# A change to a kernel

A Trainium2 kernel in Tile for eight cores. Each change is traced through the code before it is run; then its result is given, and at the end why.

## The reference

~~~python
import numpy as np
import jax
import jax.numpy as jnp
def _softmax(x, axis=-1):
    return jax.nn.softmax(x, axis=axis)
def _gelu(x):
    return jax.nn.gelu(x, approximate=True)
def _silu(x):
    return jax.nn.silu(x)
def _sigmoid(x):
    return jax.nn.sigmoid(x)
def _layernorm(x, axis=-1, eps=1e-05):
    m = jnp.mean(x, axis=axis, keepdims=True)
    v = jnp.var(x, axis=axis, keepdims=True)
    return (x - m) / jnp.sqrt(v + eps)
def _scatter_add(tgt, idx, src, axis=0):
    return tgt.at[idx].add(src)
def _segment_sum(src, seg, n):
    return jax.ops.segment_sum(src, seg, n)
kernel_name = 'mk_adj_resnorm_d4_adj_r2_9e31ba'
def setup_float32(seed: int=0):
    np.random.seed(seed)
    _w = jnp.asarray
    def _rec_inputs():
        import jax
        import jax.numpy as jnp
        _gk = jax.random.key(0)
        x = -0.000929 + 1 * jax.random.normal(jax.random.fold_in(_gk, 1), (4096, 64), jnp.float32)
        _a = jax.random.bernoulli(jax.random.fold_in(_gk, 2), 0.00390625, (4096, 4096))
        _a = jnp.logical_or(_a, jnp.swapaxes(_a, -1, -2))
        _a = jnp.logical_or(_a, jnp.eye(4096, dtype=bool))
        _af = _a.astype(jnp.float32)
        adj = _af
        return (x, adj)
    x, adj = _rec_inputs()
    def _L0_gnn_setup():
        import jax, jax.numpy as jnp
        import numpy as np
        N = 8192
        F_IN = 64
        F_OUT = 64
        key = jax.random.key(0)
        k1, k2, k3 = jax.random.split(key, 3)
        x = jax.random.normal(k1, (N, F_IN), dtype=jnp.float32)
        adj = jax.random.randint(k2, (N, N), 0, 2).astype(jnp.float32)
        W = jax.random.normal(k3, (F_IN, F_OUT), dtype=jnp.float32) * (1.0 / np.sqrt(F_IN))
        b = jnp.zeros((F_OUT,), dtype=jnp.float32)
        return {'x': x, 'adj': adj, 'W': W, 'b': b}
    _L0_gnn_all = _L0_gnn_setup()
    _L0_gnn_in = {k: v for k, v in _L0_gnn_all.items() if k in ('W', 'b')}
    del _L0_gnn_all
    def _L1_gnn_setup():
        import jax, jax.numpy as jnp
        import numpy as np
        N = 2048
        F = 64
        H = 8
        D = 8
        key = jax.random.key(0)
        k1, k2, k3, k4, k5, k6 = jax.random.split(key, 6)
        X = jax.random.normal(k1, (N, F), dtype=jnp.float32)
        A = (jax.random.uniform(k2, (N, N)) < 0.01).astype(jnp.float32)
        A = jnp.maximum(A, jnp.eye(N, dtype=jnp.float32))
        lim_w = np.sqrt(6.0 / (F + H * D)).astype(np.float32)
        W = jax.random.uniform(k3, (F, H * D), minval=-lim_w, maxval=lim_w, dtype=jnp.float32)
        lim_a = np.sqrt(6.0 / (1 + H * D)).astype(np.float32)
        att_self = jax.random.uniform(k4, (H, D), minval=-lim_a, maxval=lim_a, dtype=jnp.float32)
        att_neigh = jax.random.uniform(k5, (H, D), minval=-lim_a, maxval=lim_a, dtype=jnp.float32)
        bias = jnp.zeros((H, D), dtype=jnp.float32)
        return {'X': X, 'A': A, 'W': W, 'att_self': att_self, 'att_neigh': att_neigh, 'bias': bias}
    _L1_gnn_all = _L1_gnn_setup()
    _L1_gnn_in = {k: v for k, v in _L1_gnn_all.items() if k in ('W', 'att_self', 'att_neigh', 'bias')}
    del _L1_gnn_all
    def _L2_gnn_setup():
        import jax, jax.numpy as jnp
        import numpy as np
        N = 4096
        F_IN = 64
        F_OUT = 64
        K = 4
        key = jax.random.key(0)
        k1, k2, k3 = jax.random.split(key, 3)
        x = jax.random.normal(k1, (N, F_IN), dtype=jnp.float32)
        L = jax.random.normal(k2, (N, N), dtype=jnp.float32) * (1.0 / np.sqrt(N))
        weight = jax.random.normal(k3, (K, F_IN, F_OUT), dtype=jnp.float32) * (1.0 / np.sqrt(F_IN))
        return {'x': x, 'L': L, 'weight': weight}
    _L2_gnn_all = _L2_gnn_setup()
    _L2_gnn_in = {k: v for k, v in _L2_gnn_all.items() if k in ('weight',)}
    del _L2_gnn_all
    def _L3_gnn_setup():
        import jax, jax.numpy as jnp
        import numpy as np
        F_CONST = 1.0
        B_CONST = 0.1
        R_CONST = 0.01
        N, DIM = (4096, 64)
        key = jax.random.key(0)
        k1, k2 = jax.random.split(key)
        x = jax.random.uniform(k1, (N, DIM), dtype=jnp.float32)
        A = jax.random.uniform(k2, (N, N), dtype=jnp.float32)
        return {'t': 0, 'x': x, 'A': A}
    _L3_gnn_all = _L3_gnn_setup()
    _L3_gnn_in = {k: v for k, v in _L3_gnn_all.items() if k in ()}
    del _L3_gnn_all
    return {'x': x, 'adj': adj, 'L0_gnn_W': _L0_gnn_in['W'], 'L0_gnn_b': _L0_gnn_in['b'], 'L1_gnn_W': _L1_gnn_in['W'], 'L1_gnn_att_self': _L1_gnn_in['att_self'], 'L1_gnn_att_neigh': _L1_gnn_in['att_neigh'], 'L1_gnn_bias': _L1_gnn_in['bias'], 'L2_gnn_weight': _L2_gnn_in['weight']}
def reference_float32(x, adj, L0_gnn_W, L0_gnn_b, L1_gnn_W, L1_gnn_att_self, L1_gnn_att_neigh, L1_gnn_bias, L2_gnn_weight):
    import jax
    import jax.numpy as jnp
    def _L0_gnn_ref(x, adj, W, b):
        import jax, jax.numpy as jnp
        import numpy as np
        N = 8192
        F_IN = 64
        F_OUT = 64
        deg = adj.sum(axis=0) + 1.0
        dinv = jnp.where(deg > 0, jax.lax.rsqrt(deg), 0.0)
        xw = x @ W
        z = dinv[:, None] * xw
        out = dinv[:, None] * (adj.T @ z + z) + b
        return jax.nn.relu(out)
    def _L1_gnn_ref(X, A, W, att_self, att_neigh, bias):
        import jax, jax.numpy as jnp
        import numpy as np
        N = 2048
        F = 64
        H = 8
        D = 8
        feats = (X @ W).reshape(-1, H, D)
        a_self = jnp.einsum('nhd,hd->nh', feats, att_self)
        a_neigh = jnp.einsum('nhd,hd->nh', feats, att_neigh)
        scores = a_self.T[:, :, None] + a_neigh.T[:, None, :]
        scores = jax.nn.leaky_relu(scores, negative_slope=0.2)
        scores = scores + (-10000000000.0 * (1.0 - A))[None, :, :]
        attn = jax.nn.softmax(scores, axis=-1)
        out = jnp.einsum('hij,jhd->ihd', attn, feats)
        out = out + bias[None, :, :]
        out = out.reshape(-1, H * D)
        return jax.nn.relu(out)
    def _L2_gnn_ref(x, L, weight):
        import jax, jax.numpy as jnp
        import numpy as np
        N = 4096
        F_IN = 64
        F_OUT = 64
        K = 4
        terms = [x, L @ x]
        for _ in range(2, K):
            terms.append(2.0 * (L @ terms[-1]) - terms[-2])
        feature = jnp.stack(terms, axis=0)
        return jnp.einsum('kni,kio->no', feature, weight)
    def _L3_gnn_ref(t, x, A):
        import jax, jax.numpy as jnp
        import numpy as np
        F_CONST = 1.0
        B_CONST = 0.1
        R_CONST = 0.01
        N, DIM = (4096, 64)
        Ax = A @ x
        outer = R_CONST * jnp.sum(x * Ax, axis=1, keepdims=True)
        return F_CONST - B_CONST * x - outer
    x = _layernorm(x + _L0_gnn_ref(x, adj, L0_gnn_W, L0_gnn_b), axis=-1)
    x = _layernorm(x + _L1_gnn_ref(x, adj, L1_gnn_W, L1_gnn_att_self, L1_gnn_att_neigh, L1_gnn_bias), axis=-1)
    x = _layernorm(x + _L2_gnn_ref(x, adj, L2_gnn_weight), axis=-1)
    x = _layernorm(x + _L3_gnn_ref(0, x, adj), axis=-1)
    return x
_drawn_inputs = setup_float32
def setup_float32(seed=0):
    import zlib
    import numpy as np
    out = dict(_drawn_inputs(seed))
    spreads = {'L0_gnn_b': (0.0, 0.1), 'L1_gnn_bias': (0.0, 0.1)}
    factors = {'L1_gnn_att_self': 9.302}
    for name, (base, spread) in spreads.items():
        noise = np.random.default_rng([zlib.crc32(name.encode()), seed]).standard_normal(out[name].shape)
        drawn = base * np.exp(spread * noise) if base else spread * noise
        out[name] = jnp.asarray(drawn.astype(out[name].dtype))
    for name, factor in factors.items():
        out[name] = (out[name] * factor).astype(out[name].dtype)
    return out
def setup_inputs():
    return {k: jnp.asarray(v).astype(jnp.bfloat16) for k, v in setup_float32(0).items()}
def reference(**inputs):
    out = reference_float32(**{k: v.astype(jnp.float32) for k, v in inputs.items()})
    return jax.tree.map(lambda v: v.astype(jnp.bfloat16), out)
~~~

## The kernel

This version passes the check below. Lines that stand in the diff are not repeated here, as marked.

~~~python
from concourse import mybir, bass
BF = mybir.dt.bfloat16
F32 = mybir.dt.float32
AF = mybir.ActivationFunctionType
# ... lines 5 to 21 stand in the diff
    with tc.sbuf_pool(name="big", bufs=1) as big, tc.sbuf_pool(name="small", bufs=1) as sm, \
         tc.sbuf_pool(name="work", bufs=3) as wk:
# ... lines 24 to 34 stand in the diff
        nc.scalar.dma_start(out=w1[:, 0:64], in_=ins["L1_gnn_W"][:, :])
        b0 = sm.tile([128, 64], BF, name="b0")
        nc.scalar.dma_start(out=b0[:], in_=ins["L0_gnn_b"][:].unsqueeze(0).to_broadcast((128, 64)))
        b1 = sm.tile([128, 64], BF, name="b1")
        nc.scalar.dma_start(out=b1[:], in_=ins["L1_gnn_bias"][:, :].rearrange("h d -> (h d)").unsqueeze(0).to_broadcast((128, 64)))
        asn = sm.tile([64, 2], BF, name="asn")
        nc.scalar.dma_start(out=asn[:, 0:1], in_=ins["L1_gnn_att_self"][:, :].rearrange("h d -> (h d)").unsqueeze(1))
        nc.scalar.dma_start(out=asn[:, 1:2], in_=ins["L1_gnn_att_neigh"][:, :].rearrange("h d -> (h d)").unsqueeze(1))
        w2 = sm.tile([128, 4, 64], BF, name="w2")
        for half in range(2):
            nc.scalar.dma_start(out=w2[64 * half:64 * half + 64, :, :], in_=ins["L2_gnn_weight"][:, :, :].rearrange("k i o -> i k o"))
        ident = sm.tile([128, 128], BF, name="ident")
        nc.vector.memset(ident[:], 1.0)
# ... lines 48 to 55 stand in the diff
        nc.gpsimd.affine_select(out=hm[:], in_=hm[:], pattern=[[8, 8]], compare_op=ALU.is_ge, fill=0.0, base=7, channel_multiplier=-1)
        asel = sm.tile([64, 16], BF, name="asel")
        nc.vector.tensor_tensor(out=asel[:, 0:8], in0=hm[:], in1=asn[:, 0:1].to_broadcast((64, 8)), op=ALU.mult)
        nc.vector.tensor_tensor(out=asel[:, 8:16], in0=hm[:], in1=asn[:, 1:2].to_broadcast((64, 8)), op=ALU.mult)
        wc01 = sm.tile([128, 64], BF, name="wc01")
        nc.vector.tensor_copy(out=wc01[0:64, :], in_=w2[0:64, 0, :])
# ... lines 62 to 78 stand in the diff
        def layernorm(name, xin, outs_):
            st = sm.tile([128, 4, 6], F32, name=name + "_st")
            mv = sm.tile([128, 4, 2], F32, name=name + "_mv")
            rs = sm.tile([128, 4], F32, name=name + "_rs")
            for t in range(4):
                nc.vector.bn_stats(out=st[:, t, :], in_=xin[:, t, :])
            for t in range(4):
                nc.vector.bn_aggr(out=mv[:, t, :], in_=st[:, t, :])
            nc.vector.tensor_scalar(out=rs[:], in0=mv[:, :, 1], scalar1=1e-5, scalar2=None, op0=ALU.add)
            nc.scalar.activation(out=rs[:], in_=rs[:], func=AF.Ln)
            nc.scalar.activation(out=rs[:], in_=rs[:], func=AF.Exp, scale=-0.5)
# ... lines 90 to 101 stand in the diff
                cc.wait_inc(s, inc, acquire=[o[:]])
            with tc.psum_pool(name="ps0", bufs=1) as ps0, tc.psum_pool(name="pst", bufs=5) as pst:
                pwt = ps0.tile([64, 64], BF, name="pwt")
                nc.tensor.transpose(pwt[:], w1[:, 0:64], ident[0:64, 0:64])
                wt = sm.tile([64, 64], BF, name="wt")
                nc.vector.tensor_copy(out=wt[:], in_=pwt[:])
# ... lines 108 to 114 stand in the diff
                xt0 = sm.tile([64, 512], BF, name="xt0")
                nc.vector.tensor_copy(out=xt0[:], in_=pxt[:])
                pxw = ps0.tile([128, 4, 64], F32, name="pxw")
# ... lines 118 to 168 stand in the diff
                pxt1 = ps0.tile([64, 512], BF, name="pwt")
                for t in range(4):
                    nc.tensor.transpose(pxt1[:, t * 128:(t + 1) * 128], x1b[:, t, :], ident[:])
                xt1 = sm.tile([64, 512], BF, name="xt1")
                nc.vector.tensor_copy(out=xt1[:], in_=pxt1[:])
                pf = ps0.tile([128, 4, 80], F32, name="pxw")
# ... lines 175 to 232 stand in the diff
                h1 = sm.tile([128, 4, 64], F32, name="h1")
                nc.vector.tensor_tensor(out=h1[:].rearrange("p t (h d) -> p t h d", d=8), in0=pov[:, :, :, 0:8], in1=rden[:].unsqueeze(3).to_broadcast((128, 4, 8, 8)), op=ALU.mult)
                nc.vector.tensor_tensor(out=h1[:], in0=h1[:], in1=b1[:].unsqueeze(1).to_broadcast((128, 4, 64)), op=ALU.add)
                nc.vector.scalar_tensor_tensor(out=h1[:], in0=h1[:], scalar=0.0, in1=x1f[:], op0=ALU.max, op1=ALU.add)
                x2f = sm.tile([128, 4, 64], F32, name="x2f")
                x2b = sm.tile([128, 4, 64], BF, name="x2b")
                layernorm("ln1", h1, [x2b, x2f])
            with tc.psum_pool(name="ps2", bufs=1) as ps2, tc.psum_pool(name="ps3", bufs=2) as ps3:
                def spmm(src):
                    pa = ps3.tile([128, 4, 64], F32, name="pa")
                    for t in range(4):
                        for jt in range(32):
                            R, tj = divmod(jt, 4)
                            nc.tensor.matmul(pa[:, t, :], lhsT=at[:, jt, t * 128:(t + 1) * 128], rhs=src[:, R, tj, :], start=jt == 0, stop=jt == 31)
                    return pa
                pout = ps2.tile([128, 4, 64], F32, name="pout")
                nc.tensor.matmul(pout[:].rearrange("p t f -> p (t f)"), lhsT=ident[:], rhs=zeros[:, 0:256], start=True, stop=False, skip_group_check=True)
                ag(xg[0], x2b)
                c01 = sm.tile([128, 4, 128], BF, name="c01")
                nc.vector.tensor_copy(out=c01[:, :, 0:64], in_=x2b[:])
                pa = spmm(xg[0])
                t1b = sm.tile([128, 4, 64], BF, name="t1b")
                nc.vector.tensor_copy(out=t1b[:], in_=pa[:])
                ag(xg[1], t1b)
                nc.vector.tensor_copy(out=c01[:, :, 64:128], in_=t1b[:])
                pc = ps2.tile([128, 512], BF, name="pc")
                for t in range(4):
                    nc.tensor.transpose(pc[:, t * 128:(t + 1) * 128], c01[:, t, :], ident[:])
                c01t = sm.tile([128, 512], BF, name="c01t")
                nc.scalar.copy(out=c01t[:], in_=pc[:])
                for t in range(4):
                    nc.tensor.matmul(pout[:, t, :], lhsT=c01t[:, t * 128:(t + 1) * 128], rhs=wc01[:], start=False, stop=False, skip_group_check=True)
                pa = spmm(xg[1])
                t2b = sm.tile([128, 4, 64], BF, name="t2b")
                nc.vector.scalar_tensor_tensor(out=t2b[:], in0=pa[:], scalar=2.0, in1=x2f[:], op0=ALU.mult, op1=ALU.subtract)
                ag(xg[2], t2b)
                pc2 = ps2.tile([64, 512], BF, name="pc2")
                for t in range(4):
                    nc.tensor.transpose(pc2[:, t * 128:(t + 1) * 128], t2b[:, t, :], ident[:])
                t2t = sm.tile([64, 512], BF, name="t2t")
                nc.scalar.copy(out=t2t[:], in_=pc2[:])
                for t in range(4):
                    nc.tensor.matmul(pout[:, t, :], lhsT=t2t[:, t * 128:(t + 1) * 128], rhs=w2[0:64, 2, :], start=False, stop=False, skip_group_check=True)
                pT = ps2.tile([128, 512], F32, name="pT")
                for q in range(16):
                    for u in range(2):
                        jt = 2 * q + u
                        R, tj = divmod(jt, 4)
                        nc.tensor.matmul(pT[64 * u:64 * u + 64, :], lhsT=xg[2][:, R, tj, :], rhs=at[:, jt, :], start=q == 0, stop=q == 15)
                t3t = sm.tile([128, 512], BF, name="t3t")
                nc.vector.tensor_copy(out=t3t[:, 0:256], in_=pT[:, 0:256])
                nc.scalar.copy(out=t3t[:, 256:512], in_=pT[:, 256:512])
                for t in range(4):
                    nc.tensor.matmul(pout[:, t, :], lhsT=t3t[:, t * 128:(t + 1) * 128], rhs=wc3[:], start=False, stop=True, skip_group_check=True)
                h2 = sm.tile([128, 4, 64], F32, name="h2")
                nc.vector.tensor_tensor(out=h2[:], in0=pout[:], in1=x2f[:], op=ALU.add)
# ... lines 289 to 298 stand in the diff
                nc.vector.tensor_reduce(out=outer[:], in_=pr[:], axis=AX.X, op=ALU.add)
# ... lines 300 to 304 stand in the diff
~~~

## The check

Each version is built for the chip and then run in the instruction-level simulator with its race detector on. The run must end, and the outputs must be finite and agree with the reference within bounds. A version can fail by a data race, a semaphore race, a deadlock, NaN or inf, wrong values, a read of memory that it has not written, or a refusal by the build. The simulator fills memory that was never written with NaN and refuses most reads of bytes that still belong to an earlier tile. Tile gives a tile its slot at its first write; tiles of one tag take their slots in the order in which the code first writes them, while other ready work may be reordered; a deadlock over slots is found when the kernel is built.

## Change 1, to the kernel above

~~~diff
--- before.py
+++ after.py
@@ -5,17 +5,11 @@
 ALU = mybir.AluOpType
 AX = mybir.AxisListType
 CORES = [list(range(8))]
-NACT = 3
-ACT_HEADS = list(range(8 - NACT, 8))
-DVE_HEADS = list(range(0, 8 - NACT))
-ND = len(DVE_HEADS)
-PV = 72
-PD = 9 * NACT
-PW = PV + PD + 8
+NACT_JT = 24
 RCL = 1.0e13
 def input_shard_spec():
     c = ("core_a", "core_b", "hbm")
-    return {"x": (c, None), "adj": (c, None)}
+    return {"x": (c, None)}
 def kernel(tc, ins, outs):
     nc = tc.nc
     x, adj, out = ins["x"], ins["adj"], outs[0]
@@ -24,11 +18,20 @@
         nc.scalar.preload_act_table_set("natural_log_exp_and_others")
         a_n = big.tile([128, 4, 4096], BF, name="a_n")
         at = big.tile([128, 32, 512], BF, name="at")
-        adjv = adj[:, :].rearrange("(p t) j -> p t j", t=4)
+        ac = big.tile([128, 32, 512], BF, name="ac")
+        pid = nc.sync.partition_id()
+        gpid = nc.gpsimd.partition_id()
+        adjc = adj[:, bass.ds(pid * 512, 512)].rearrange("(r p t) j -> p r t j", p=128, t=4)
+        adjr = adj[bass.ds(pid * 512, 512), :].rearrange("(p t) j -> p t j", t=4)
+        adjg = adj[bass.ds(gpid * 512, 512), :].rearrange("(p t) j -> p t j", t=4)
         xb0 = sm.tile([128, 4, 64], BF, name="xb0")
         nc.scalar.dma_start(out=xb0[:], in_=x[:, :].rearrange("(p t) f -> p t f", t=4))
         for R in range(8):
-            nc.sync.dma_start(out=a_n[:, :, R * 512:(R + 1) * 512], in_=adjv[:, :, R * 512:(R + 1) * 512])
+            nc.sync.dma_start(out=ac[:, 4 * R:4 * R + 4, :], in_=adjc[:, R, :, :])
+        def load_rows(eng, src, R):
+            eng.dma_start(out=a_n[:, :, R * 512:(R + 1) * 512], in_=src[:, :, R * 512:(R + 1) * 512])
+        for R in range(2):
+            load_rows(nc.sync, adjr, R)
         w0 = sm.tile([64, 64], BF, name="w0")
         nc.scalar.dma_start(out=w0[:], in_=ins["L0_gnn_W"][:, :])
         w1 = sm.tile([64, 80], BF, name="w1")
@@ -48,8 +51,10 @@
         nc.gpsimd.affine_select(out=ident[:], in_=ident[:], pattern=[[-1, 128]], compare_op=ALU.is_equal, fill=0.0, base=0, channel_multiplier=1)
         ones = sm.tile([128, 1], BF, name="ones")
         nc.vector.memset(ones[:], 1.0)
-        zeros = sm.tile([128, 288], BF, name="zeros")
+        zeros = sm.tile([128, 512], BF, name="zeros")
         nc.vector.memset(zeros[:], 0.0)
+        sel = sm.tile([128, 4, 9], BF, name="sel")
+        nc.vector.tensor_copy(out=sel[:], in_=ident[:].rearrange("p (q e) -> p q e", q=4)[:, :, 0:9])
         hm = sm.tile([64, 8], F32, name="hm")
         nc.vector.memset(hm[:], 1.0)
         nc.gpsimd.affine_select(out=hm[:], in_=hm[:], pattern=[[-8, 8]], compare_op=ALU.is_ge, fill=0.0, base=0, channel_multiplier=1)
@@ -62,17 +67,16 @@
         nc.vector.tensor_tensor(out=wc01[64:128, :], in0=w2[64:128, 1, :], in1=w2[64:128, 3, :], op=ALU.subtract)
         wc3 = sm.tile([128, 64], BF, name="wc3")
         nc.vector.tensor_scalar(out=wc3[:], in0=w2[:, 3, :], scalar1=2.0, scalar2=None, op0=ALU.mult)
-        wrep = sm.tile([64, ND, 128], BF, name="wrep")
+        wrep = sm.tile([64, 8, 128], BF, name="wrep")
         xwf = sm.tile([128, 4, 64], F32, name="xwf")
         deg = sm.tile([128, 4], F32, name="deg")
         dinv = sm.tile([128, 4], F32, name="dinv")
-        degp = sm.tile([128, 8, 4], F32, name="degp")
-        degr = sm.tile([128, 8, 4], F32, name="degr")
-        part = sm.tile([128, 8, 256], BF, name="part")
-        partr = sm.tile([128, 8, 256], BF, name="partr")
-        xg = [sm.tile([128, 8, 4, 64], BF, name=f"xg{i}") for i in range(5)]
-        gat = sm.tile([128, 8, 4, PW], BF, name="gat")
-        pay = sm.tile([128, 4, PW], BF, name="pay")
+        xg = [sm.tile([128, 8, 4, 64], BF, name=f"xg{i}") for i in range(3)]
+        gth = sm.tile([128, 8, 4, 8], BF, name="gth")
+        gv = sm.tile([128, 8, 4, 72], BF, name="gv")
+        gd = sm.tile([128, 32, 72], BF, name="gd")
+        payv = sm.tile([128, 4, 72], BF, name="payv")
+        payt = sm.tile([128, 4, 8], BF, name="payt")
         def col(jt):
             R, t = divmod(jt, 4)
             return slice(R * 512 + t, (R + 1) * 512, 4)
@@ -90,12 +94,8 @@
             for o in outs_:
                 for t in range(4):
                     nc.vector.tensor_scalar(out=o[:, t, :], in0=xin[:, t, :], scalar1=mv[:, t, 0:1], scalar2=rs[:, t:t + 1], op0=ALU.subtract, op1=ALU.mult)
-        with tc.collective(replica_groups=CORES, shared_outs=[degr[:], partr[:], gat[:]] + [g[:] for g in xg], sems=8) as cc:
+        with tc.collective(replica_groups=CORES, shared_outs=[gth[:], gv[:]] + [g[:] for g in xg], sems=8) as cc:
             sems = list(cc.sems)
-            def a2a(o, i):
-                s = sems.pop()
-                inc = cc.remote_dma_broadcast_einops(o[:], i[:], remote_sem=s, rearrange="R P S F -> S P R F")
-                cc.wait_inc(s, inc, acquire=[o[:]])
             def ag(o, i):
                 s = sems.pop()
                 inc = cc.remote_dma_broadcast_einops(o[:], i[:], remote_sem=s, repeat="R P T F -> S P R T F")
@@ -108,7 +108,7 @@
                 pwa = ps0.tile([64, 16], F32, name="pxw")
                 nc.tensor.matmul(pwa[:], lhsT=wt[:], rhs=asel[:], start=True, stop=True)
                 nc.vector.tensor_copy(out=w1[:, 64:80], in_=pwa[:])
-                nc.vector.tensor_copy(out=wrep[:], in_=w1[:, 64:64 + ND].unsqueeze(2).to_broadcast((64, ND, 128)))
+                nc.vector.tensor_copy(out=wrep[:], in_=w1[:, 64:72].unsqueeze(2).to_broadcast((64, 8, 128)))
                 pxt = ps0.tile([64, 512], BF, name="pwt")
                 for t in range(4):
                     nc.tensor.transpose(pxt[:, t * 128:(t + 1) * 128], xb0[:, t, :], ident[:])
@@ -118,51 +118,49 @@
                 for t in range(4):
                     nc.tensor.matmul(pxw[:, t, :], lhsT=xt0[:, t * 128:(t + 1) * 128], rhs=w0[:], start=True, stop=True)
                 nc.vector.tensor_copy(out=xwf[:], in_=pxw[:])
-                pdeg = ps0.tile([128, 32], F32, name="pdeg")
-                for j2 in range(16):
-                    pt = pst.tile([128, 2, 512], BF, name="pt")
-                    for u in range(2):
-                        jt = 2 * j2 + u
-                        for t in range(4):
-                            nc.tensor.transpose(pt[:, u, t * 128:(t + 1) * 128], a_n[:, t, col(jt)], ident[:])
-                        for t in range(4):
-                            nc.tensor.matmul(pdeg[:, jt:jt + 1], lhsT=a_n[:, t, col(jt)], rhs=ones[:], start=t == 0, stop=t == 3)
-                    if j2 % 2 == 0:
-                        nc.vector.tensor_copy(out=at[:, 2 * j2:2 * j2 + 2, :], in_=pt[:])
-                    else:
-                        nc.scalar.copy(out=at[:, 2 * j2:2 * j2 + 2, :], in_=pt[:])
-                nc.vector.tensor_copy(out=degp[:], in_=pdeg[:].rearrange("p (r t) -> p r t", t=4))
-                a2a(degr, degp)
-                nc.vector.tensor_reduce(out=deg[:], in_=degr[:].rearrange("p r t -> p t r"), axis=AX.X, op=ALU.add)
+                pdeg = ps0.tile([128, 4], F32, name="pdeg")
+                nc.tensor.matmul(pdeg[:], lhsT=ident[:], rhs=zeros[:, 0:4], start=True, stop=False, skip_group_check=True)
+                for it in range(32):
+                    for t in range(4):
+                        nc.tensor.matmul(pdeg[:, t:t + 1], lhsT=ac[:, it, t::4], rhs=ones[:], start=False, stop=it == 31, skip_group_check=True)
+                nc.vector.tensor_scalar(out=deg[:], in0=pdeg[:], scalar1=1.0, scalar2=None, op0=ALU.add)
                 msk = sm.tile([128, 4], F32, name="msk")
-                nc.vector.tensor_scalar(out=deg[:], in0=deg[:], scalar1=1.0, scalar2=None, op0=ALU.add)
+                degc = sm.tile([128, 4], F32, name="degc")
+                nc.vector.tensor_scalar(out=degc[:], in0=deg[:], scalar1=1e-18, scalar2=None, op0=ALU.max)
+                nc.scalar.activation(out=dinv[:], in_=degc[:], func=AF.Ln)
+                nc.scalar.activation(out=dinv[:], in_=dinv[:], func=AF.Exp, scale=-0.5)
                 nc.vector.tensor_scalar(out=msk[:], in0=deg[:], scalar1=0.0, scalar2=None, op0=ALU.is_gt)
-                nc.vector.tensor_scalar(out=deg[:], in0=deg[:], scalar1=1e-18, scalar2=None, op0=ALU.max)
-                nc.scalar.activation(out=dinv[:], in_=deg[:], func=AF.Ln)
-                nc.scalar.activation(out=dinv[:], in_=dinv[:], func=AF.Exp, scale=-0.5)
                 nc.vector.tensor_tensor(out=dinv[:], in0=dinv[:], in1=msk[:], op=ALU.mult)
                 zb = sm.tile([128, 4, 64], BF, name="zb")
                 nc.vector.tensor_tensor(out=zb[:], in0=xwf[:], in1=dinv[:].unsqueeze(2).to_broadcast((128, 4, 64)), op=ALU.mult)
-                for q in range(4):
-                    pp = pst.tile([128, 8, 64], F32, name="pt")
-                    for u in range(8):
-                        jt = q * 8 + u
-                        for t in range(4):
-                            nc.tensor.matmul(pp[:, u, :], lhsT=a_n[:, t, col(jt)], rhs=zb[:, t, :], start=t == 0, stop=t == 3)
-                    dst = part[:, 2 * q:2 * q + 2, :]
-                    if q % 2 == 0:
-                        nc.vector.tensor_copy(out=dst, in_=pp[:].rearrange("p (r t) f -> p r (t f)", t=4))
-                    else:
-                        nc.scalar.copy(out=dst, in_=pp[:].rearrange("p (r t) f -> p r (t f)", t=4))
-                a2a(partr, part)
-                psum0 = ps0.tile([128, 256], F32, name="pxw")
-                nc.tensor.matmul(psum0[:], lhsT=ident[:], rhs=zb[:].rearrange("p t f -> p (t f)"), start=True, stop=False)
-                for R in range(8):
-                    nc.tensor.matmul(psum0[:], lhsT=ident[:], rhs=partr[:, R, :], start=False, stop=R == 7)
+                ag(xg[2], zb)
+                for R in range(2, 8):
+                    load_rows(nc.gpsimd, adjg, R)
+                def transposes(R, engs):
+                    for h2 in range(2):
+                        pt = pst.tile([128, 2, 512], BF, name="pt")
+                        for u in range(2):
+                            jt = 4 * R + 2 * h2 + u
+                            for t in range(4):
+                                nc.tensor.transpose(pt[:, u, t * 128:(t + 1) * 128], a_n[:, t, col(jt)], ident[:])
+                        jt = 4 * R + 2 * h2
+                        if engs[h2] == "v":
+                            nc.vector.tensor_copy(out=at[:, jt:jt + 2, :], in_=pt[:])
+                        else:
+                            nc.scalar.copy(out=at[:, jt:jt + 2, :], in_=pt[:])
+                for R in range(2):
+                    transposes(R, "va")
+                psum0 = ps0.tile([128, 4, 64], F32, name="pxw")
+                nc.tensor.matmul(psum0[:].rearrange("p t f -> p (t f)"), lhsT=ident[:], rhs=zb[:].rearrange("p t f -> p (t f)"), start=True, stop=False, skip_group_check=True)
+                for t in range(4):
+                    for it in range(32):
+                        nc.tensor.matmul(psum0[:, t, :], lhsT=ac[:, it, t::4], rhs=xg[2][:, it // 4, it % 4, :], start=False, stop=it == 31, skip_group_check=True)
                 h0 = sm.tile([128, 4, 64], F32, name="h0")
-                nc.vector.tensor_tensor(out=h0[:], in0=psum0[:].rearrange("p (t f) -> p t f", t=4), in1=dinv[:].unsqueeze(2).to_broadcast((128, 4, 64)), op=ALU.mult)
+                nc.vector.tensor_tensor(out=h0[:], in0=psum0[:], in1=dinv[:].unsqueeze(2).to_broadcast((128, 4, 64)), op=ALU.mult)
                 nc.vector.tensor_tensor(out=h0[:], in0=h0[:], in1=b0[:].unsqueeze(1).to_broadcast((128, 4, 64)), op=ALU.add)
                 nc.vector.scalar_tensor_tensor(out=h0[:], in0=h0[:], scalar=0.0, in1=xb0[:], op0=ALU.max, op1=ALU.add)
+                for R in range(2, 5):
+                    transposes(R, "aa")
                 x1f = sm.tile([128, 4, 64], F32, name="x1f")
                 x1b = sm.tile([128, 4, 64], BF, name="x1b")
                 layernorm("ln0", h0, [x1b, x1f])
@@ -175,58 +173,89 @@
                 for t in range(4):
                     nc.tensor.matmul(pf[:, t, :], lhsT=xt1[:, t * 128:(t + 1) * 128], rhs=w1[:], start=True, stop=True)
                 beta = sm.tile([128, 4, 8], F32, name="beta")
-                delt = sm.tile([128, 4, 8], F32, name="delt")
                 rr = sm.tile([128, 4, 8], F32, name="rr")
-                nc.scalar.activation(out=beta[:], in_=pf[:, :, 72:80], func=AF.Exp)
-                payV = pay[:, :, 0:72].rearrange("p t (h e) -> p t h e", e=9)
-                payD = pay[:, :, 72:72 + PD].rearrange("p t (h e) -> p t h e", e=9)
-                nc.scalar.activation(out=delt[:], in_=pf[:, :, 72:80], func=AF.Exp, scale=0.2)
                 thf = sm.tile([128, 4, 8], F32, name="thf")
                 nc.scalar.activation(out=thf[:], in_=pf[:, :, 72:80], func=AF.Exp, scale=-0.8)
+                nc.vector.tensor_scalar(out=payt[:], in0=thf[:], scalar1=-1.0, scalar2=None, op0=ALU.mult)
+                ag(gth, payt)
+                nc.scalar.activation(out=beta[:], in_=pf[:, :, 72:80], func=AF.Exp)
+                nc.scalar.activation(out=rr[:], in_=pf[:, :, 64:72], func=AF.Exp, scale=0.8)
+                payV = payv[:].rearrange("p t (h e) -> p t h e", e=9)
                 fv = pf[:, :, 0:64].rearrange("p t (h d) -> p t h d", d=8)
                 nc.vector.tensor_tensor(out=payV[:, :, :, 0:8], in0=fv, in1=beta[:].unsqueeze(3).to_broadcast((128, 4, 8, 8)), op=ALU.mult)
                 nc.vector.tensor_copy(out=payV[:, :, :, 8], in_=beta[:])
-                nc.vector.tensor_tensor(out=payD[:, :, :, 0:8], in0=fv[:, :, ND:8, :], in1=delt[:, :, ND:8].unsqueeze(3).to_broadcast((128, 4, NACT, 8)), op=ALU.mult)
-                nc.vector.tensor_copy(out=payD[:, :, :, 8], in_=delt[:, :, ND:8])
-                nc.vector.tensor_copy(out=pay[:, :, PV + PD:PV + PD + ND], in_=thf[:, :, 0:ND])
-                nc.vector.tensor_scalar(out=pay[:, :, PV + PD + ND:PW], in0=thf[:, :, ND:8], scalar1=-1.0, scalar2=None, op0=ALU.mult)
-                ag(gat, pay)
-                nc.scalar.activation(out=rr[:], in_=pf[:, :, 64:72], func=AF.Exp, scale=0.8)
+                ag(gv, payv)
+                rb = [sm.tile([128, 4, 512], BF, name=f"rb{g}") for g in range(2)]
+                def make_rb(g):
+                    for q in range(4):
+                        pr = pst.tile([128, 512], F32, name="pt")
+                        nc.tensor.matmul(pr[:], lhsT=wrep[:, 4 * g + q, :], rhs=xt1[:], start=True, stop=True)
+                        nc.scalar.activation(out=rb[g][:, q, :], in_=pr[:], func=AF.Exp, scale=0.8)
+                    nc.vector.tensor_scalar(out=rb[g][:], in0=rb[g][:], scalar1=RCL, scalar2=1.0 / RCL, op0=ALU.min, op1=ALU.max)
+                make_rb(0)
                 nc.vector.tensor_scalar(out=rr[:], in0=rr[:], scalar1=RCL, scalar2=1.0 / RCL, op0=ALU.min, op1=ALU.max)
-                diag = sm.tile([128, 4, NACT, 128], BF, name="diag")
-                for t in range(4):
-                    for k in range(NACT):
-                        nc.vector.tensor_scalar(out=diag[:, t, k, :], in0=ident[:], scalar1=rr[:, t, ND + k:ND + k + 1], scalar2=None, op0=ALU.mult)
-                rb = sm.tile([128, ND, 512], BF, name="rb")
-                for h in range(ND):
-                    pr = pst.tile([128, 512], F32, name="pt")
-                    nc.tensor.matmul(pr[:], lhsT=wrep[:, h, :], rhs=xt1[:], start=True, stop=True)
-                    nc.scalar.activation(out=rb[:, h, :], in_=pr[:], func=AF.Exp, scale=0.8)
-                nc.vector.tensor_scalar(out=rb[:], in0=rb[:], scalar1=RCL, scalar2=1.0 / RCL, op0=ALU.min, op1=ALU.max)
-            with tc.psum_pool(name="pso", bufs=1) as pso, tc.psum_pool(name="psd", bufs=2) as psd:
+                diag = sm.tile([128, 4, 4, 128], BF, name="diag")
+                for t in range(4):
+                    for k in range(4):
+                        nc.vector.tensor_scalar(out=diag[:, t, k, :], in0=ident[:], scalar1=rr[:, t, 4 + k:5 + k], scalar2=None, op0=ALU.mult)
+                for R in range(5, 8):
+                    transposes(R, "va")
+                make_rb(1)
+            with tc.psum_pool(name="pso", bufs=1) as pso, tc.psum_pool(name="psd", bufs=5) as psd:
+                acc = [pso.tile([128, 512], F32, name=f"acc{g}") for g in range(2)]
                 po = pso.tile([128, 4, 72], F32, name="po")
-                nc.tensor.matmul(po[:].rearrange("p t f -> p (t f)"), lhsT=ident[:], rhs=zeros[:], start=True, stop=False, skip_group_check=True)
+                for g in range(2):
+                    nc.tensor.matmul(acc[g][:], lhsT=ident[:], rhs=zeros[:], start=True, stop=False, skip_group_check=True)
+                nc.tensor.matmul(po[:].rearrange("p t f -> p (t f)"), lhsT=ident[:], rhs=zeros[:, 0:288], start=True, stop=False, skip_group_check=True)
+                gvv = gv[:].rearrange("p r t (h e) -> p (r t) h e", e=9)
+                gthv = gth[:].rearrange("p r t h -> p (r t) h")
+                gdv = gd[:].rearrange("p j (h e) -> p j h e", e=9)
+                for q in range(4):
+                    nc.gpsimd.tensor_tensor(out=gdv[:, 8 * q:8 * q + 8], in0=gvv[:, 8 * q:8 * q + 8], in1=gthv[:, 8 * q:8 * q + 8, :].unsqueeze(3).to_broadcast((128, 8, 8, 9)), op=ALU.mult)
+                def dve_unit(jt, g):
+                    w = wk.tile([128, 4, 512], BF, name="wd")
+                    for q in range(4):
+                        nc.vector.tensor_scalar(out=w[:, q, :], in0=rb[g][:, q, :], scalar1=gthv[:, jt, 4 * g + q:4 * g + q + 1], scalar2=0.0, op0=ALU.add, op1=ALU.max)
+                    nc.vector.tensor_tensor(out=w[:], in0=w[:], in1=at[:, jt, :].unsqueeze(1).to_broadcast((128, 4, 512)), op=ALU.mult)
+                    return w
+                def act_pe(jt):
+                    pds = [psd.tile([128, 512], F32, name="pd") for k in range(4)]
+                    for t in range(4):
+                        for k in range(4):
+                            nc.tensor.matmul(pds[k][:, t * 128:(t + 1) * 128], lhsT=a_n[:, t, col(jt)], rhs=diag[:, t, k, :], start=True, stop=True)
+                    w = wk.tile([128, 4, 512], BF, name="wa")
+                    for k in range(4):
+                        nc.scalar.activation(out=w[:, k, :], in_=pds[k][:], func=AF.Relu, bias=gthv[:, jt, 4 + k:5 + k])
+                    return w
+                def final(jt, g, w, last):
+                    for q in range(4):
+                        h = 4 * g + q
+                        nc.tensor.matmul(acc[g][32 * q:32 * q + 9, :], lhsT=gv[:, jt // 4, jt % 4, 9 * h:9 * h + 9], rhs=w[:, q, :], start=False, stop=last, skip_group_check=True, tile_position=(0, 32 * q))
+                def delta(jt, last):
+                    for t in range(4):
+                        nc.tensor.matmul(po[:, t, :], lhsT=at[:, jt, t * 128:(t + 1) * 128], rhs=gd[:, jt, :], start=False, stop=False, skip_group_check=True)
+                act_set = [jt for jt in range(32) if (jt * NACT_JT) // 32 != ((jt - 1) * NACT_JT) // 32]
+                pend = []
                 for jt in range(32):
-                    R, tj = divmod(jt, 4)
-                    g = gat[:, R, tj, :]
-                    last = jt == 31
-                    w = wk.tile([128, 8, 512], BF, name="w")
-                    wm = wk.tile([128, ND, 512], BF, name="wm")
-                    pds = [psd.tile([128, 512], F32, name=f"pd{k}") for k in range(NACT)]
-                    for t in range(4):
-                        for k in range(NACT):
-                            nc.tensor.matmul(pds[k][:, t * 128:(t + 1) * 128], lhsT=a_n[:, t, col(jt)], rhs=diag[:, t, k, :], start=True, stop=True)
-                    for k in range(NACT):
-                        o = PV + PD + ND + k
-                        nc.scalar.activation(out=w[:, ND + k, :], in_=pds[k][:], func=AF.Relu, bias=g[:, o:o + 1])
-                    for h in range(ND):
-                        nc.vector.tensor_scalar(out=wm[:, h, :], in0=rb[:, h, :], scalar1=g[:, PV + PD + h:PV + PD + h + 1], scalar2=None, op0=ALU.max)
-                    nc.vector.tensor_tensor(out=w[:, 0:ND, :], in0=wm[:], in1=at[:, jt, :].unsqueeze(1).to_broadcast((128, ND, 512)), op=ALU.mult)
-                    for t in range(4):
-                        nc.tensor.matmul(po[:, t, 9 * ND:72], lhsT=at[:, jt, t * 128:(t + 1) * 128], rhs=g[:, PV:PV + PD], start=False, stop=False, skip_group_check=True)
-                    for h in range(8):
-                        for t in range(4):
-                            nc.tensor.matmul(po[:, t, 9 * h:9 * h + 9], lhsT=w[:, h, t * 128:(t + 1) * 128], rhs=g[:, 9 * h:9 * h + 9], start=False, stop=last, skip_group_check=True)
+                    w1_ = act_pe(jt) if jt in act_set else None
+                    w0_ = dve_unit(jt, 0)
+                    if w1_ is None:
+                        w1_ = dve_unit(jt, 1)
+                    for args in pend:
+                        final(*args)
+                    pend = [(jt, 0, w0_, jt == 31), (jt, 1, w1_, jt == 31)]
+                    if jt >= 4:
+                        delta(jt - 4, False)
+                for jt in range(28, 32):
+                    delta(jt, False)
+                for args in pend:
+                    final(*args)
+                accs = [sm.tile([128, 512], BF, name=f"accs{g}") for g in range(2)]
+                nc.vector.tensor_copy(out=accs[0][:], in_=acc[0][:])
+                nc.scalar.copy(out=accs[1][:], in_=acc[1][:])
+                for g in range(2):
+                    for t in range(4):
+                        nc.tensor.matmul(po[:, t, 36 * g:36 * g + 36], lhsT=accs[g][:, t * 128:(t + 1) * 128], rhs=sel[:].rearrange("p q e -> p (q e)"), start=False, stop=True, skip_group_check=True)
                 pov = po[:].rearrange("p t (h e) -> p t h e", e=9)
                 rden = sm.tile([128, 4, 8], F32, name="rden")
                 nc.vector.reciprocal(out=rden[:], in_=pov[:, :, :, 8])
@@ -289,10 +318,10 @@
                 x3f = sm.tile([128, 4, 64], F32, name="x3f")
                 x3b = sm.tile([128, 4, 64], BF, name="x3b")
                 layernorm("ln2", h2, [x3b, x3f])
-                ag(xg[3], x3b)
+                ag(xg[0], x3b)
                 y = sm.tile([128, 4, 64], F32, name="y")
                 nc.vector.tensor_scalar(out=y[:], in0=x3f[:], scalar1=0.9, scalar2=1.0, op0=ALU.mult, op1=ALU.add)
-                pa = spmm(xg[3])
+                pa = spmm(xg[0])
                 pr = sm.tile([128, 4, 64], F32, name="pr")
                 nc.vector.tensor_tensor(out=pr[:], in0=pa[:], in1=x3f[:], op=ALU.mult)
                 outer = sm.tile([128, 4], F32, name="outer")
@@ -300,5 +329,5 @@
                 nc.vector.scalar_tensor_tensor(out=y[:], in0=outer[:].unsqueeze(2).to_broadcast((128, 4, 64)), scalar=-0.01, in1=y[:], op0=ALU.mult, op1=ALU.add)
                 ob = sm.tile([128, 4, 64], BF, name="ob")
                 layernorm("ln3", y, [ob])
-                ag(xg[4], ob)
-        nc.sync.dma_start(out=out[:, :].rearrange("(r p t) f -> p r (t f)", p=128, t=4), in_=xg[4][:].rearrange("p r t f -> p r (t f)"))
+                ag(xg[1], ob)
+        nc.sync.dma_start(out=out[:, :].rearrange("(r p t) f -> p r (t f)", p=128, t=4), in_=xg[1][:].rearrange("p r t f -> p r (t f)"))
~~~

### Trace

1. Hunks in order.
 - Header: `NACT_JT = 24`; `adj` leaves the shard spec, so each core holds the whole matrix.
 - Loads: new `ac` [128,32,512]; `adjc` by columns, `adjr`/`adjg` by rows, all offset by a partition id; `a_n` blocks 0-1 load on sync, 2-7 later on gpsimd.
 - Constants: `zeros` grows to 512 columns; new `sel` [128,4,9].
 - Buffers: `wrep` has 8 heads; `xg` shrinks to 3; `gth`, `gv`, `gd`, `payv`, `payt` replace `gat` and `pay`; the degree and partial buffers go.
 - Collective: `a2a` removed, shared outputs renamed, `sems=8` kept.
 - Layer 0: degree and aggregation use `ac`; transposes move into a helper.
 - Layer 1: two payloads, `rb[0..1]`, `diag` for heads 4-7, PSUM `acc0`, `acc1`, `po`, tag "pd" with 5 slots, tags "wd" and "wa".
 - Tail: `xg[0]` and `xg[1]` are reused.

2. Loads and layer-0 indices. `ac[p, 4R+t, j]` is adj[512R+4p+t, 512·pid+j]. In `lhsT=ac[:, it, t::4]`, output partition p' is local column 4p'+t. Trip it=0 takes source nodes 4p, it=17 takes R=4, t=1, and it=31 takes R=7, t=3. `rhs=xg[2][:, it // 4, it % 4, :]` names the same nodes. `pdeg` is seeded by a start=True matmul against `zeros[:, 0:4]`, which sets the written bits of all four columns; the rest accumulate. `psum0` is seeded over all 256 columns with `zb`. The `+ 1.0` is now applied as `deg` is written. Whether the partition id equals the shard index of `x` is not in the printed lines; nothing rests on that here.

3. Semaphores and shared outputs. The calls are `ag` on xg[2], gth, gv, xg[0], xg[1], xg[2], xg[0], xg[1]: 8, against `sems=8`. Can a peer overwrite xg[2] with `t2b` while this core still reads `zb` data? A peer sends `t2b` only after receiving this core's `t1b`, which depends through x1, x2 and the first spmm on the finished `psum0` reads. For xg[0], a peer's `x3b` needs this core's `t2b`, which follows its spmm(xg[1]), itself after its `t1b` and so after spmm(xg[0]). For xg[1], a peer's `ob` needs this core's `x3b`, which follows `t2b`. All three reuses are ordered by data.

4. Space. In the first PSUM scope `pwt`, `pxw` and `pdeg` take 3 banks and "pt" takes 5: 8 in all. In the second, `acc0`, `acc1` and `po` (1152 bytes) take 3 and "pd" takes 5: 8 again. In SBUF, `big` is 98304 bytes, "wd" and "wa" are 3 × 4096 each, 24576 together, and the small pool is about 60 KiB. The sum is near 180 KiB, well under the 208 KiB usable.

5. Slots. `act_set` tests 3·jt//4 for a change, so jt=0,2,3,4,6,... are in it and 1,5,...,29 are not. Does "wd" run out? At jt=1 the pending list holds one wd and two are written: 3. At jt=2 jt=0's has been consumed, two are pending and one is written: 3. At jt=31 one is pending and one is written. "wa" holds at most 2. For "pd", four tiles are first written in order k=0..3; the next call takes the fifth slot, then waits on Relu reads of the earlier unit, which depend on no later matmul. No cycle.

6. Column-tiled output. `acc[g][32 * q:32 * q + 9, :]` with `tile_position=(0, 32 * q)` starts at 0/32/64/96. The Trainium skill's TensorE page requires the column tile to match the output's start partition, and it does. The seed `zeros[:]` through `ident` writes all 128 partitions and 512 columns, so rows 9-31 of each quadrant are zero rather than NaN when `accs` is copied. `sel[p,q,e]` is ident[p,32q+e], so the final matmul returns head 4g+q, element e, to `po[:, t, 36g+9q+e]`. Columns t*128+p of `at`, `rb` and `xt1` all mean node 4p+t.

7. New operands. `gthv[:, jt, ...:+1]` is a bf16 [128,1] pointer beside an immediate 0.0; the skill's scalar-operand page lets a pointer keep its own dtype next to an fp32 immediate. The GpSimd multiply takes `gvv`, `gthv` and `gdv`, all SBUF, so the ban on PSUM operands is kept. `gv` and `gth` are filled by `ag` with its acquire. `at` is complete once blocks 5-7 are transposed ahead of the attention loop.

8. Arithmetic of the attention. Let beta_j = exp(n_j), thf_j = exp(-0.8 n_j), r_i = exp(0.8 s_i). Up to a row factor that cancels in the division, the weight is beta_j·max(r_i, thf_j), which equals beta_j·relu(r_i − thf_j) + beta_j·thf_j. The earlier code stored `delt` = beta·thf with a plus sign in `payD` for the ScalarE heads and used a true max for the others.

9. Which sign do the new terms carry? `nc.vector.tensor_scalar(out=payt[:], in0=thf[:], scalar1=-1.0, ...)` makes `gth` = −thf. The vector unit computes max(rb + gth, 0)·A = A·relu(r − thf), as wanted. The ScalarE unit computes Relu(A·r − thf), also as wanted, and zero where A is 0. So `acc` holds the positive first term.

10. The second term is `gd`, written only by `nc.gpsimd.tensor_tensor(out=gdv..., in0=gvv..., in1=gthv..., op=ALU.mult)`. That is beta·[f,1]·(−thf), minus delta. Is the minus removed later? `delta` uses `lhsT=at[...]`, `rhs=gd[:, jt, :]`: `at` is a plain 0/1 transpose copy and the matmul adds. `sel` is plus one, so `accs` adds with a plus sign. `rden` and `h1` divide `po` by its own ninth column. No printed line negates. Each edge therefore has weight beta·(relu(r − thf) − thf).

11. Size of the effect. For s_i+n_j = 0.5, the ratio r/thf is exp(0.4) = 1.49; in units of thf the true weight is 1.49 and the computed one 0.49 − 1 = −0.51. On the negative branch the true weight is +1 and the computed one −1. A row entirely on the negative branch still comes out right, since numerator and denominator flip together, and a row with one very large positive score is nearly right. Mixed rows are wrong, and the denominator of some can pass near zero. With `L1_gnn_att_self` scaled by 9.302 the scores spread over several units in both signs, so among 4096 rows × 8 heads many fall in the mixed range. Layernorm bounds each bad row, but three graph products spread them to all rows. An exact zero denominator is unlikely, so the result stays finite.

12. Weighing. Space, slots, semaphores, buffer reuse and operand rules close. The one fault is certain on every schedule: `gd` is built from the negated `gth` and added without restoring the sign. The forecast is finite outputs that disagree with the reference. The remaining doubt is whether the bounds are loose enough to hide it, given that strongly dominated rows are little affected.

Verdict before the run: it gives wrong values (chance of passing: 7 in 100).

### Result

The version gave wrong values.

~~~text
AssertionError: relative error 1.777253e-01 > 2e-2
assert 0.1777253390052733 < 0.02
~~~

## Trying a fix

Step 10 found this fault. The relative error 1.777253e-01 against 2e-2 is its effect: `po` sums a positive `acc` term and a negative `gd` term. A repair must give both one sign; negating `sel` does it in one line, because `rden` divides the common sign out.

~~~diff
--- before.py
+++ after.py
@@ -55,5 +55,5 @@
         nc.vector.memset(zeros[:], 0.0)
         sel = sm.tile([128, 4, 9], BF, name="sel")
-        nc.vector.tensor_copy(out=sel[:], in_=ident[:].rearrange("p (q e) -> p q e", q=4)[:, :, 0:9])
+        nc.vector.tensor_scalar(out=sel[:], in0=ident[:].rearrange("p (q e) -> p q e", q=4)[:, :, 0:9], scalar1=-1.0, scalar2=None, op0=ALU.mult)
         hm = sm.tile([64, 8], F32, name="hm")
         nc.vector.memset(hm[:], 1.0)
~~~

With `sel` at minus one, `po` holds minus beta·(relu(r − thf) + thf) in numerator and denominator, so `h1` gets the true ratio. Minus one is exact in bf16, `sel` has no other reader, and no tile, slot or semaphore count changes. The denominator is a sum of terms of one sign, so it stays clear of zero. The remaining risk is a second fault behind the first, or the bf16 rounding of `accs` and `gd`. Chance of passing: 87 in 100.

The patched version passed the check.

The run confirms the sign as the whole fault: `sel` at −1 alone brings the outputs within the bounds, and the single hunk was tested alone. It cures the fault, adds no order and gives up no part of the change, though `po` now holds both sums negated and relies on the division by its ninth column. Another place to mend is the product that writes `gd`. The patched version was not run on a chip.

## Why change 1 failed

Terms summed into one result must keep their signs relative to each other, whatever sign a source was stored with for another reader; a sign common to numerator and denominator cancels in the division. `gth` is stored negated for the two relu paths, `op0=ALU.add, op1=ALU.max` and `func=AF.Relu, bias=gthv[...]`, and the `gd` product reads the same buffer.

Before the change the two uses were apart: `payD` was built from the positive `delt`, the VectorE heads took a true max against positive `thf`, and only the ScalarE bias columns of `pay` were negated.

A chip would compute the same wrong weights, since the fault is in the formula.

The trace in hindsight. Steps 9 and 10 decided it. Step 5's counts of "wd" hold. Step 2's remark that nothing rests on the partition id being the shard index of `x` is too strong, since the rows and columns of `adj` are picked by that id and paired with the shard of `x`; the patched version keeps `pid` and passes, so the two do agree.

The result settles step 12's doubt whether the bounds would hide the fault.

To carry over. When a sum is rewritten as relu(r − thf) plus thf and one gathered buffer feeds both terms, follow the sign of that buffer through every product to the final accumulation.
